# Dense attention, sparse top-32 attention and two expert layers over 2048 tokens

A Trainium2 kernel in Tile, and a series of changes to it. Each change is traced through the code, then its result is given.

`run` walks 32 units, each one pair of heads by 512 queries. `by_query` finds the row maxima, `by_key` exponentiates the scores less the maximum, `mean` accumulates the weighted rows of `ckv` in PSUM, and `divide`, `scale` and `project` normalise the result and add it to `xr[g]`. Once the eight units of a group are projected, the generator `follow` carries that group through an expert layer, sparse attention with gathered rows and a second expert layer; `advance` interleaves it with the units still to come. Tiles share a few slots per tag, and tracked accesses order writers and readers across engines. `keep_in_program_order` additionally holds an instruction behind one issued on its engine before the call; the kernel makes that call directly after issuing a gather, a multiply of `rotate` in `attend`, the reciprocal in `scale`, or the `preload_act_table_set` in `attention1`.

## The inputs

The reference program's inputs, by name, type and shape:

~~~text
L0_attn_x: float32 [1, 2048, 128]
L0_attn_w_down_q: float32 [64, 128]
L0_attn_w_down_kv: float32 [64, 128]
L0_attn_w_up_q: float32 [1024, 64]
L0_attn_w_up_k: float32 [1024, 64]
L0_attn_w_up_v: float32 [1024, 64]
L0_attn_w_out: float32 [128, 1024]
L0_attn_ln_scale: float32 [128]
L0_attn_ln_bias: float32 [128]
L0_ffn_Wg: float32 [16, 128]
L0_ffn_W1: float32 [16, 128, 128]
L0_ffn_b1: float32 [16, 128]
L0_ffn_W2: float32 [16, 128, 128]
L0_ffn_b2: float32 [16, 128]
L0_ffn_W3: float32 [16, 128, 128]
L0_ffn_b3: float32 [16, 128]
L1_attn_W_dkv: float32 [128, 32]
L1_attn_W_uk: float32 [32, 512]
L1_attn_W_uv: float32 [32, 512]
L1_attn_W_dq: float32 [128, 64]
L1_attn_W_uq: float32 [64, 512]
L1_attn_W_qr: float32 [64, 256]
L1_attn_W_kr: float32 [128, 32]
L1_attn_W_out: float32 [512, 128]
L1_attn_idx_wq: float32 [128, 256]
L1_attn_idx_wk: float32 [128, 64]
L1_attn_idx_w: float32 [4]
L1_attn_raw_delta: float32 [16]
L1_ffn_t_emb: float32 [4, 128]
L1_ffn_sw1: float32 [128, 256]
L1_ffn_sb1: float32 [256]
L1_ffn_sw3: float32 [128, 256]
L1_ffn_sb3: float32 [256]
L1_ffn_sw2: float32 [256, 128]
L1_ffn_sb2: float32 [128]
L1_ffn_w1: float32 [8, 128, 128]
L1_ffn_b1: float32 [8, 128]
L1_ffn_w2: float32 [8, 128, 128]
L1_ffn_b2: float32 [8, 128]
~~~

## The kernel

This version passes the check below. Parts that the changes do not touch are left out, as marked.

~~~python
from contextlib import ExitStack
import concourse.bass as bass
import concourse.tile as tile
from concourse import bass_utils, mybir
from concourse.masks import make_identity
F32 = mybir.dt.float32
U32 = mybir.dt.uint32
BF16 = mybir.dt.bfloat16
AF = mybir.ActivationFunctionType
ALU = mybir.AluOpType
AX = mybir.AxisListType
PSUM = bass.MemoryType.PSUM
DRAM = bass.MemoryType.DRAM
P = 128
T = 2048
NT = T // P
C = 128
EPS = 1e-5
NH0, DH0 = 16, 64
NE0, NG0 = 16, 4
NH1, RK, LW = 8, 32, 64
DC1 = 32
SCALE1 = (64 + 32) ** -0.5
GONE = -3.39e38
AHEAD = -3.0e38
NK = 80 + 128
NE1 = 8
CHOSEN = [((11 * r) % NE1, (11 * r + 7919) % NE1) for r in range(8)]
NA = 2 * NT + 1
URGENT = 500
PACE = 1.2
def bcast(ap, axis, n):
    shape = list(ap.shape)
    return ap.unsqueeze(axis).to_broadcast(shape[:axis] + [n] + shape[axis:])
def rsqrt(nc, pool, v, tag):
    shape = list(v.shape)
    g = pool.tile(shape, U32, tag=tag + "g", name=tag + "g")
    r = pool.tile(shape, F32, tag=tag + "r", name=tag + "r")
    w = pool.tile(shape, F32, tag=tag + "w", name=tag + "w")
    nc.vector.tensor_scalar(g, v.bitcast(U32), 1, None, ALU.logical_shift_right)
    nc.vector.tensor_scalar(r.bitcast(U32), g, -1.0, 1597463007.0, ALU.mult, ALU.add)
    for _ in range(4):
        nc.vector.tensor_tensor(w, r, r, ALU.mult)
        nc.vector.scalar_tensor_tensor(w, w, -0.5, v, ALU.mult, ALU.mult)
        nc.vector.scalar_tensor_tensor(r, w, 1.5, r, ALU.add, ALU.mult)
    return r
def layernorm(nc, pool, src, dst, tag):
    nt = src.shape[1]
    st = pool.tile([P, nt, 6], F32, tag=tag + "st", name=tag + "st")
    mv = pool.tile([P, nt, 2], F32, tag=tag + "mv", name=tag + "mv")
# ... lines 51 to 53 left out
    v = pool.tile([P, nt], F32, tag=tag + "v", name=tag + "v")
    nc.vector.tensor_scalar(v, mv[:, :, 1], EPS, None, ALU.add)
    r = rsqrt(nc, pool, v, tag)
    for n in range(nt):
        nc.vector.tensor_scalar(
            dst[:, n, :], src[:, n, :], mv[:, n, 0:1], r[:, n : n + 1], ALU.subtract, ALU.mult
        )
def softplus(nc, pool, out, src, one, tag):
    a = pool.tile(list(out.shape), F32, tag=tag + "a", name=tag + "a", bufs=1)
    nc.scalar.activation(a, src, AF.Abs)
    nc.scalar.activation(a, a, AF.Exp, scale=-1.0)
    nc.scalar.activation(a, a, AF.Ln, bias=one)
    nc.vector.scalar_tensor_tensor(out, src, 0.0, a, ALU.max, ALU.add)
def rotate(nc, eng, pool, out1, out2, mu, cos, sin, tag, bufs=None, keep=None):
    shape = list(mu.shape)
    c = pool.tile(shape, F32, tag=tag + "c", name=tag + "c", bufs=bufs)
    s = pool.tile(shape, F32, tag=tag + "s", name=tag + "s", bufs=bufs)
    first = eng.tensor_tensor(c, mu, bcast(cos, 2, 2), ALU.mult)
    if keep is not None:
        keep(first)
    second = eng.tensor_tensor(s, mu, bcast(sin, 2, 2), ALU.mult)
    if keep is not None:
        keep(second)
    eng.tensor_tensor(out1, c[:, :, 0, :], s[:, :, 1, :], ALU.subtract)
    eng.tensor_tensor(out2, s[:, :, 0, :], c[:, :, 1, :], ALU.add)
class Program:
    def __init__(self, ctx, tc, a, out):
        self.ctx, self.tc, self.nc, self.a, self.out = ctx, tc, tc.nc, a, out
        nc = self.nc
        self.cp = ctx.enter_context(tc.tile_pool(name="const", bufs=1))
        self.dp = ctx.enter_context(tc.tile_pool(name="dram", bufs=1, space=DRAM))
        self.ps_s = ctx.enter_context(tc.tile_pool(name="ps", bufs=2, space=PSUM))
        self.ps_o = ctx.enter_context(tc.tile_pool(name="po", bufs=1, space=PSUM))
        self.ps_x = ctx.enter_context(tc.tile_pool(name="px", bufs=3, space=PSUM))
        self.ident = self.cp.tile([P, P], F32, tag="ident", name="ident")
        make_identity(nc, self.ident)
        self.one = self.cp.tile([P, 1], F32, tag="one", name="one")
        nc.vector.memset(self.one, 1.0)
        self.w = {}
    def load(self, name, shape, pool=None):
        t = (pool or self.cp).tile(shape, F32, tag=name, name=name + "_sb")
        self.nc.sync.dma_start(t, self.a[name])
        self.w[name] = t
        return t
    def x(self, name, shape=(P, 4, P), dtype=F32):
        return self.ps_x.tile(list(shape), dtype, tag="x", name=name)
    def transposed(self, src, dst, name):
        pt = self.x(name)
        for j in range(4):
            self.nc.tensor.transpose(pt[:, j, :], src[:, j, :], self.ident)
        self.nc.scalar.copy(dst, pt.rearrange("p a b -> p (a b)"))
    def prologue(self):
        tc, nc, a, ident = self.tc, self.nc, self.a, self.ident
        self.xr = [self.cp.tile([P, 4, C], F32, tag=f"xr{g}", name=f"xr{g}") for g in range(4)]
# ... lines 108 to 110 left out
        wp = self.ctx.enter_context(tc.tile_pool(name="a_w", bufs=1))
        self.keys = ExitStack()
        kp = self.keys.enter_context(tc.tile_pool(name="a_k", bufs=1, side="right"))
        prep = ExitStack()
        pp = prep.enter_context(tc.tile_pool(name="a_prep", bufs=1, side="right"))
# ... lines 116 to 118 left out
        self.cs_k = kp.tile([P, 2, T], F32, tag="csk", name="csk")
        for g in range(4):
            cols = slice(512 * g, 512 * g + 512)
            nc.sync.dma_start(self.cs_k[:, :, cols], a["cs0"][:, :, cols])
        self.wq = self.load("wuq", [P, 1024], wp)
        wv = self.load("wuv", [P, 8, 64], pp)
        wo = self.load("wo", [P, 8, 128], pp)
        self.ones = wp.tile([P, 64], F32, tag="ones", name="ones")
        nc.vector.memset(self.ones, 1.0)
        self.onesb = wp.tile([P, P], BF16, tag="onesb", name="onesb")
        nc.vector.memset(self.onesb, 1.0)
        self.identb = wp.tile([P, P], BF16, tag="identb", name="identb")
        nc.vector.tensor_copy(self.identb, ident)
        self.msps = []
        for i in range(2):
            msp = wp.tile([P, 4, 2, 64], BF16, tag=f"msp{i}", name=f"msp{i}")
            nc.vector.memset(msp, 0.0)
            self.msps.append(msp)
        hT = pp.tile([P, T], F32, tag="hT", name="hT")
        self.cq = wp.tile([P, T], F32, tag="cqd", name="cqd")
        self.ck = kp.tile([P, T], F32, tag="ckd", name="ckd")
        self.ckv = wp.tile([P, NT, 64], F32, tag="ckv", name="ckv")
        for g in range(4):
            cols = slice(512 * g, 512 * g + 512)
            xn = pp.tile([P, 4, C], F32, tag="xn", name=f"xn{g}", bufs=2)
            layernorm(nc, pp, self.xr[g], xn, "ln0")
            nc.gpsimd.tensor_tensor(self.xr[g], self.xr[g], xn, ALU.add)
            hn = pp.tile([P, 4, C], F32, tag="hn", name=f"hn{g}", bufs=2)
# ... lines 147 to 153 left out
            ps = self.ps_s.tile([P, 2, 512], F32, tag="ps", name=f"ps_c{g}")
# ... lines 155 to 160 left out
            for j in range(4):
                n = 4 * g + j
                nc.tensor.matmul(pc[:, j, :], hT[:, n * P : n * P + P], wd[:, 128:192], start=True, stop=True)
            nc.scalar.copy(self.ckv[:, 4 * g : 4 * g + 4, :], pc)
        self.wvo = wp.tile([P, 8, C], F32, tag="wvo", name="wvo")
        for par in range(2):
            rows = slice(64 * par, 64 * par + 64)
            for h in range(2):
                pv = self.x(f"ps_vo{par}_{h}")
# ... lines 170 to 175 left out
        self.kd = [self.dp.tile([P, T], F32, tag=f"kd{pr}", name=f"kd{pr}") for pr in range(8)]
        self.kst = kp
        self.qk = self.ctx.enter_context(tc.tile_pool(name="a_qk", bufs=3))
        self.ep = self.ctx.enter_context(tc.tile_pool(name="a_e", bufs=6))
        self.am = self.ctx.enter_context(tc.tile_pool(name="a_sm", bufs=2))
        self.qs, self.ms, self.mrows, self.pos = {}, {}, {}, {}
        self.accs, self.outs, self.pts, self.kcs, self.csq = {}, {}, {}, {}, {}
    UNITS = [(pr, g) for g in range(4) for pr in range(8)]
    HALVES = (slice(0, 64), slice(64, P))
    def rope(self, pr, which, g):
        nc = self.nc
        cols = slice(512 * g, 512 * g + 512)
        if which == "q":
            src, w = self.cq, self.wq
            if g not in self.csq:
                self.csq[g] = self.qk.tile([P, 2, 512], F32, tag="csq", name=f"csq{g}", bufs=1)
                nc.sync.dma_start(self.csq[g], self.a["cs0"][:, :, cols])
            cs = self.csq[g]
            dst = self.qs[(pr, g)] = self.qk.tile([P, 512], F32, tag="q", name=f"q{pr}_{g}", bufs=4)
        else:
            src, w, cs = self.ck, self.wk, self.cs_k[:, :, cols]
            dst = self.kst.tile([P, 512], F32, tag="kst", name=f"kst{pr}_{g}", bufs=2)
        ps = self.ps_s.tile([P, 2, 512], F32, tag="ps", name=f"ps_{which}{pr}_{g}")
        for i, rows in enumerate(self.HALVES):
            nc.tensor.matmul(
                ps[:, i, :], w[rows, 128 * pr : 128 * pr + 128], src[rows, cols], start=True, stop=True
            )
        t = self.ep.tile([P, 2, 512], F32, tag="e", name=f"t_{which}{pr}_{g}")
        nc.vector.tensor_tensor(t, ps, cs, ALU.mult)
        nc.gpsimd.tensor_tensor(dst, t[:, 0, :], t[:, 1, :], ALU.add)
        if which == "k":
            nc.sync.dma_start(self.kd[pr][:, cols], dst)
    def keys_of(self, u, c, side):
        pr = self.UNITS[u][0]
        t = self.kcs[(u, c, side)] = self.qk.tile([P, 512], F32, tag="k" + side, name=f"k{side}{u}_{c}")
        self.nc.sync.dma_start(t, self.kd[pr][:, 512 * c : 512 * c + 512])
    def by_query(self, u, i):
        nc = self.nc
        kc, qt = divmod(i, 4)
        if i == 0:
            self.ms[u] = self.am.tile([P, 4, 4, 2], F32, tag="mx", name=f"mx{u}")
        q, k = self.qs[self.UNITS[u]], self.kcs[(u, kc, "a")]
        ps = self.ps_s.tile([P, 2, 512], F32, tag="ps", name=f"pa{u}_{i}")
        for h, rows in enumerate(self.HALVES):
            nc.tensor.matmul(ps[:, h, :], q[rows, qt * P : qt * P + P], k[rows, :], start=True, stop=True)
        with self.tc.high_priority(URGENT):
            nc.vector.tensor_reduce(self.ms[u][:, qt, kc, :], ps, axis=AX.X, op=ALU.max)
    def negate(self, u):
        nc = self.nc
        m = self.am.tile([P, 4, 2], F32, tag="m", name=f"m{u}")
        r = self.am.tile([P, 4, 2], F32, tag="r", name=f"r{u}")
        msp = self.msps[u % 2]
        nc.vector.tensor_reduce(m, self.ms.pop(u).rearrange("p q c h -> p q h c"), axis=AX.X, op=ALU.max)
        nc.vector.tensor_scalar(m, m, -1.0, None, ALU.mult)
        nc.vector.tensor_copy(msp[:, :, :, 0], m)
        nc.vector.tensor_tensor(r, m, msp[:, :, :, 0], ALU.subtract)
        nc.vector.tensor_copy(msp[:, :, :, 1], r)
        nc.vector.tensor_tensor(msp[:, :, :, 2], r, msp[:, :, :, 1], ALU.subtract)
    def turn(self, u):
        nc = self.nc
        pm = self.x(f"pt{u}", dtype=BF16)
        for qt in range(4):
            nc.tensor.transpose(
                pm[:, qt, :], self.msps[u % 2][:, qt, :, :].rearrange("p a b -> p (a b)"), self.identb
            )
        self.mrows[u] = self.am.tile([P, 512], BF16, tag="mrow", name=f"mrow{u}")
        nc.scalar.copy(self.mrows[u], pm.rearrange("p a b -> p (a b)"))
    def by_key(self, u, kb):
        nc = self.nc
        q, k, mrow = self.qs[self.UNITS[u]], self.kcs[(u, kb // 4, "b")], self.mrows[u]
        c = slice(P * (kb % 4), P * (kb % 4) + P)
        ps = self.ps_s.tile([P, 2, 512], F32, tag="ps", name=f"pb{u}_{kb}")
        for h, rows in enumerate(self.HALVES):
            nc.tensor.matmul(ps[:, h, :], k[rows, c], q[rows, :], start=True, stop=False)
        for h, rows in enumerate(self.HALVES):
            nc.tensor.matmul(ps[:, h, :], self.onesb[rows, :], mrow[rows, :], start=False, stop=True)
        e = self.pts[(u, kb)] = self.ep.tile([P, 2, 512], F32, tag="e", name=f"e{u}_{kb}")
        with self.tc.high_priority(URGENT):
            nc.scalar.activation(e, ps, AF.Exp, scale=DH0**-0.5)
        dve = kb % 3 == 2
        eng, tag = (nc.vector, "ad") if dve else (nc.gpsimd, "ap")
        if kb in (1, 5):
            first = self.pts[(u, 0 if kb == 1 else 2)]
            acc = self.accs[(u, dve)] = self.am.tile([P, 2, 512], F32, tag=tag, name=f"{tag}{u}", bufs=1 + (not dve))
            eng.tensor_tensor(acc, first, e, ALU.add)
        elif kb not in (0, 2):
            acc = self.accs[(u, dve)]
            eng.tensor_tensor(acc, acc, e, ALU.add)
    def mean(self, u, kb):
        nc = self.nc
        if kb == 0:
            self.pos[u] = self.ps_o.tile([P, 512], F32, tag="po", name=f"po{u}")
        e = self.pts[(u, kb)]
        for h, cols in enumerate(self.HALVES):
            nc.tensor.matmul(
                self.pos[u][cols, :], self.ckv[:, kb, :], e[:, h, :], start=(kb == 0), stop=(kb == NT - 1)
            )
        if kb == NT - 1:
            o = self.outs[u] = self.am.tile([P, 512], F32, tag="o", name=f"o{u}", bufs=1)
            nc.scalar.copy(o, self.pos.pop(u))
            for i in range(NT):
                del self.pts[(u, i)]
    def divide(self, u):
        nc = self.nc
        pm = self.x(f"psu{u}", [P, 512])
        for i, dve in enumerate((True, False)):
            acc = self.accs.pop((u, dve))
            for h, cols in enumerate(self.HALVES):
                nc.tensor.matmul(pm[cols, :], self.ones, acc[:, h, :], start=(i == 0), stop=(i == 1))
        self.sums = self.am.tile([P, 512], F32, tag="rs", name=f"rs{u}", bufs=1)
        nc.scalar.copy(self.sums, pm)
    def scale(self, u, j):
        nc = self.nc
        o, c = self.outs[u], slice(P * j, P * j + P)
        self.tc.keep_in_program_order(nc.vector.reciprocal(self.sums[:, c], self.sums[:, c]))
        nc.vector.tensor_tensor(o[:, c], o[:, c], self.sums[:, c], ALU.mult)
    def project(self, u):
        nc = self.nc
        pr, g = self.UNITS[u]
        o = self.outs.pop(u)
        pm = self.x(f"pp{u}")
        for j in range(4):
            nc.tensor.matmul(pm[:, j, :], o[:, P * j : P * j + P], self.wvo[:, pr, :], start=True, stop=True)
        nc.vector.tensor_tensor(self.xr[g], self.xr[g], pm, ALU.add)
    def run(self):
        self.prologue()
# ... lines 302 to 304 left out
        NU = len(self.UNITS)
        BEHIND = 5
# ... lines 307 to 309 left out
        def advance(us):
            nonlocal stream, owed
            if stream is None:
                return
            owed += us * PACE
            while owed > 0 and stream is not None:
                cost = next(stream, None)
                if cost is None:
                    stream = None
                else:
                    owed -= cost
        for s in range(4 * NU + BEHIND + 5):
            u, j = divmod(s, 4)
            ub, jb = divmod(s - BEHIND, 4)
            um, jm = divmod(s - BEHIND - 1, 4)
            if u < NU and j == 0 and u + 1 < NU:
                self.rope(self.UNITS[u + 1][0], "q", self.UNITS[u + 1][1])
            if u + 1 < 8:
                self.rope(u + 1, "k", j)
            if s == 4 * 8:
                self.keys.close()
            if s + 2 < 4 * NU:
                self.keys_of((s + 2) // 4, (s + 2) % 4, "a")
            sb = s + 2 - BEHIND
            if 0 <= sb < 4 * NU:
                self.keys_of(sb // 4, sb % 4, "b")
            for i in range(4):
                if u < NU:
                    self.by_query(u, 4 * j + i)
                advance(1.0)
                if 0 <= ub < NU:
                    self.by_key(ub, 4 * jb + i)
                if jm == 1 and 0 <= um - 1 < NU:
                    self.scale(um - 1, i)
                advance(1.0)
            if u < NU and j == 3:
                self.negate(u)
            if jm == 0 and 0 <= um - 1 < NU:
                self.divide(um - 1)
            for i in range(4):
                if 0 <= um < NU:
                    self.mean(um, 4 * jm + i)
                if i % 2 == 1:
                    advance(2.0)
            if u < NU and j == 3:
                self.turn(u)
            if jm == 2 and 0 <= um - 1 < NU:
                self.project(um - 1)
                if um % 8 == 0:
                    if stream is not None:
                        for _ in stream:
                            pass
                    stream, owed = self.follow(um // 8 - 1), 0.0
        if stream is not None:
            for _ in stream:
                pass
    def tables(self, pp):
        tc, nc, w = self.tc, self.nc, self.w
        for name, shape in (
            ("wg", [P, NE0]), ("b13", [P, 2, NE0]), ("b2", [P, 512]), ("first4", [P, 4, 4]),
            ("first16", [P, 16, 16]), ("wck", [P, 64]), ("wdq1", [P, 64]), ("iwq", [P, 256]),
            ("iwk", [P, 128]), ("iw", [P, 4]), ("vmask", [P, 2, P]), ("sb", [P, 5]),
            ("eb", [P, 2, 2, 8]),
        ):
            self.load(name, shape)
        for name, shape in (
            ("wuqT", [P, 4, 64]), ("wukT", [P, 4, 32]), ("wuvT", [P, 4, 32]), ("wout", [P, 4, C]),
            ("rd", [P, 16]), ("tab1", [P, 2, NA, 16]), ("smask", [P, 2, 2, NK]),
        ):
            self.load(name, shape, pp)
        self.smask = self.cp.tile([P, 2, 2, NK], BF16, tag="smask_b", name="smask_b")
        nc.vector.tensor_copy(self.smask, w["smask"])
        wq = self.wq1 = self.cp.tile([64, NH1, 64], F32, tag="wq1", name="wq1")
        nc.sync.dma_start(wq[:, :, 32:64], self.a["wqr"])
        self.hb = self.cp.tile([P, NE0 + 2], F32, tag="hb", name="hb")
        nc.vector.tensor_scalar(self.hb[:, 0:NE0], w["b13"][:, 0, :], 0.5, None, ALU.mult)
        nc.vector.tensor_scalar(self.hb[:, NE0:], w["sb"][:, 0:2], 0.5, None, ALU.mult)
        half = self.cp.tile([P, 1], F32, tag="half", name="half")
        nc.vector.tensor_scalar(half, w["sb"][:, 4:5], 0.5, None, ALU.mult)
        self.ob = self.cp.tile([P, 8], F32, tag="ob", name="ob")
        nc.vector.tensor_tensor(self.ob, w["eb"][:, 1, 0, :], w["eb"][:, 1, 1, :], ALU.add)
        nc.vector.tensor_scalar(self.ob, self.ob, 0.25, half, ALU.mult, ALU.add)
        PI = 3.14159265358979
        LIM = 3.141592
        sg = pp.tile([P, 16], F32, tag="sg", name="sg")
        nc.scalar.activation(sg, w["rd"], AF.Sigmoid)
        ar = pp.tile([P, 2, 16], F32, tag="ar", name="ar")
        nc.vector.tensor_scalar(ar[:, 0, :], sg, 2 * PI, -PI, ALU.mult, ALU.add)
        nc.vector.tensor_scalar(ar[:, 1, :], sg, PI, None, ALU.mult)
        nc.vector.tensor_scalar(ar, ar, LIM, -LIM, ALU.min, ALU.max)
        sd = pp.tile([P, 2, 16], F32, tag="sd", name="sd")
        nc.scalar.activation(sd, ar, AF.Sin)
        cd = pp.tile([P, 16], F32, tag="cd", name="cd")
        nc.vector.tensor_tensor(cd, sd[:, 1, :], sd[:, 1, :], ALU.mult)
        nc.vector.tensor_scalar(cd, cd, -2.0, 1.0, ALU.mult, ALU.add)
        cs = self.cs = self.cp.tile([P, 2, NA, 16], F32, tag="cs", name="cs")
        tab = w["tab1"]
        tt = [pp.tile([P, 2, NA, 16], F32, tag=f"tt{i}", name=f"tt{i}") for i in range(2)]
# ... lines 408 to 414 left out
        wvo = self.wvo1 = self.cp.tile([32, NH1, C], F32, tag="wvo1", name="wvo1")
# ... lines 416 to 425 left out
        self.table = self.dp.tile([T, 64], F32, tag="table", name="table")
        self.kT = self.cp.tile([P, T], F32, tag="kT", name="kT")
        self.kiT = self.cp.tile([P, T], F32, tag="kiT", name="kiT")
    def follow(self, g):
        for stage in (self.experts0, self.attention1, self.experts1):
            with ExitStack() as sc:
                yield from stage(sc, g)
    def weights(self, pool, i, name):
        t = pool.tile([P, 3, P], F32, tag="wx", name=name)
        self.nc.sync.dma_start(t, self.a["wx"][:, i])
        return t
    def experts0(self, sc, g):
        nc, w, xr = self.nc, self.w, self.xr[g]
        sm = sc.enter_context(self.tc.tile_pool(name="b_sm", bufs=1, side="right"))
        hp = sc.enter_context(self.tc.tile_pool(name="b_h", bufs=2, side="right"))
        wp = sc.enter_context(self.tc.tile_pool(name="b_w", bufs=4, side="right"))
        wx = [self.weights(wp, e, f"wb{g}_{e}") for e in range(2)]
        xn = sm.tile([P, 4, C], F32, tag="xn", name=f"xn1_{g}")
        layernorm(nc, sm, xr, xn, "ln1")
        yield 5.0
        xT = sm.tile([P, 512], F32, tag="xT", name=f"xT1_{g}")
# ... lines 447 to 451 left out
        s = sm.tile([P, 4, NE0], F32, tag="s", name=f"gs{g}")
# ... lines 453 to 457 left out
        def below(v, n, first, k, tag):
            shape = [P, 4, n, n]
            gt = sm.tile(shape, F32, tag="gt", name=f"gt{tag}{g}")
            eq = sm.tile(shape, F32, tag="eq", name=f"eq{tag}{g}")
# ... lines 462 to 467 left out
            rank = sm.tile([P, 4, n], F32, tag="rank" + tag, name=f"rank{tag}{g}")
# ... lines 469 to 471 left out
        gm = sm.tile([P, 4, NG0], F32, tag="gm", name=f"gm{g}")
# ... lines 473 to 476 left out
        goff = sm.tile([P, 4, NG0], F32, tag="goff", name=f"goff{g}")
        nc.vector.tensor_scalar(goff, gsel, 1.0, None, ALU.subtract)
        ms = sm.tile([P, 4, NE0], F32, tag="ms", name=f"ms{g}")
# ... lines 480 to 484 left out
        we = sm.tile([P, 4, 32], F32, tag="we", name=f"we{g}")
        wh = sm.tile([P, 4, NE0], F32, tag="wh", name=f"wh{g}")
        nc.vector.memset(we, 0.0)
        nc.vector.tensor_tensor(we[:, :, 0:NE0], s, esel, ALU.mult)
        ws = sm.tile([P, 4], F32, tag="ws", name=f"ws{g}")
        wr = sm.tile([P, 4], F32, tag="wr", name=f"wr{g}")
# ... lines 491 to 498 left out
        wt = sm.tile([P, P], F32, tag="wt", name=f"wt{g}")
# ... lines 500 to 523 left out
    def hidden(self, pool, wx, xT, b1, hb1, b3, name):
# ... lines 525 to 528 left out
        th = pool.tile([P, 512], F32, tag="th", name="th" + name)
        z = pool.tile([P, 512], F32, tag="z", name="z" + name)
        nc.scalar.activation(th, p1, AF.Tanh, scale=0.5, bias=hb1)
        nc.scalar.activation(z, p1, AF.Identity, bias=b1)
        h = pool.tile([P, 512], F32, tag="h", name="h" + name)
# ... lines 534 to 536 left out
    def attention1(self, sc, g):
# ... lines 538 to 540 left out
        st = sc.enter_context(tc.tile_pool(name="c_st", bufs=1, side="right"))
        cols = slice(512 * g, 512 * g + 512)
        cqT = st.tile([64, 512], F32, tag="cqT", name=f"cqT1_{g}")
        qiT = [st.tile([P, 512], F32, tag=f"qiT{i}", name=f"qiT{g}_{i}") for i in range(2)]
        with ExitStack() as prep:
            pp = prep.enter_context(tc.tile_pool(name="c_prep", bufs=1, side="right"))
            xn = pp.tile([P, 4, C], F32, tag="xn", name=f"xn2_{g}")
            layernorm(nc, pp, xr, xn, "ln2")
            yield 5.0
            xT = pp.tile([P, 512], F32, tag="xT", name=f"xT2_{g}")
# ... lines 551 to 555 left out
            kg = pp.tile([P, 4, 64], F32, tag="kg", name=f"kg{g}")
# ... lines 557 to 572 left out
            kl = pp.tile([P, 4, 2, 64], F32, tag="kl", name=f"kl{g}")
# ... lines 574 to 582 left out
            for j in range(4):
                nc.tensor.transpose(pt[:, j, :], kl[:, j, :, :].rearrange("p a b -> p (a b)"), ident)
            nc.scalar.copy(kT[:, cols], pt.rearrange("p a b -> p (a b)"))
            yield 1.0
        sm = sc.enter_context(tc.tile_pool(name="c_sm", bufs=2, side="right"))
        gathers = []
        def pay(us):
            for _ in range(min(len(gathers), max(1, round(us / 1.8)))):
                gathers.pop(0)()
            return us
        def index_scores(n):
            width = 64 + 128 * n
            q = slice(P * (n % 4), P * (n % 4) + P)
            v = sm.tile([P, T - 64], F32, tag="v", name=f"v{n}", bufs=1)
            for lo in range(0, width, 512):
                hi = min(lo + 512, width)
                for h in range(4):
                    rows = slice(64 * (h % 2), 64 * (h % 2) + 64)
                    pi = self.x(f"pi{n}_{lo}_{h}", [P, 512])
                    nc.tensor.matmul(pi[:, : hi - lo], qiT[h // 2][rows, q], kiT[rows, lo:hi], start=True, stop=True)
                    if h == 0:
                        nc.vector.tensor_scalar(v[:, lo:hi], pi[:, : hi - lo], 0.0, w["iw"][:, 0:1], ALU.max, ALU.mult)
                    else:
                        rl = sm.tile([P, 512], F32, tag="rl", name=f"rl{n}_{lo}_{h}")
# ... lines 607 to 620 left out
        def choose(n):
            v = self.v
            us = v.shape[1] / 950 + 0.1
            ix = sm.tile([P, RK], U32, tag="ix", name=f"ix{n}")
            ixT = sm.tile([P, RK], U32, tag="ixT", name=f"ixT{n}")
            kv = sm.tile([P, RK, 64], F32, tag="kv", name=f"kv{n}")
            for r in range(RK // 8):
                m8 = sm.tile([P, 8], F32, tag="m8", name=f"m8_{n}_{r}")
                nc.vector.max(m8, v)
                yield pay(us)
                nc.vector.max_index(ix[:, 8 * r : 8 * r + 8], m8, v)
                yield pay(us)
                if r < RK // 8 - 1:
                    nc.vector.match_replace(v, m8, v, GONE)
                    yield pay(us)
            nc.vector.transpose(ixT, ix)
            def gather(g):
                def go():
                    tc.keep_in_program_order(
                        nc.gpsimd.indirect_dma_start(
                            out=kv[:, 2 * (g % 16) + g // 16, :], out_offset=None, in_=table[0 : P * (n + 1), :],
                            in_offset=bass.IndirectOffsetOnAxis(ap=ixT[:, g : g + 1], axis=0),
                        )
                    )
                return go
            assert not gathers
            gathers.extend(gather(g) for g in range(32))
            cl = sm.tile([80, 8, 32], F32, tag="cl", name=f"cl{n}", bufs=2)
            for i in range(8):
                lo = max(n * P + 16 * i - 64, 0)
                nc.sync.dma_start(cl[:, i, :], table[lo : lo + 80, 0:32])
            self.kv, self.cl = kv, cl
        def queries(n):
            pq = self.x(f"pq{n}", [P, NH1, 64])
            q = slice(P * (n % 4), P * (n % 4) + P)
            nc.tensor.matmul(
                pq.rearrange("p a b -> p (a b)"), cqT[:, q], self.wq1.rearrange("p a b -> p (a b)"),
                start=True, stop=True,
            )
            qq = [
                sm.tile([P, 1024], F32, tag="w4", name=f"qq{n}_{i}").rearrange("p (h b d) -> p h b d", h=NH1, b=2)
                for i in range(2)
            ]
            mu = sm.tile([P, NH1, 32], F32, tag="mu", name=f"mu{n}", bufs=1)
            for i in range(2):
                nc.scalar.copy(qq[i][:, :, 0, 0:32], pq[:, :, 0:32])
            softplus(nc, sm, mu, pq[:, :, 32:64], self.one, "spq")
            yield pay(3.0)
            m4 = mu.rearrange("p h (a b) -> p h a b", a=2)
            for i, at in ((0, n), (1, NT + n)):
                q = qq[i][:, :, 0, :]
                rotate(
                    nc, nc.vector, sm, q[:, :, 32:48], q[:, :, 48:64], m4,
                    bcast(cs[:, 0, at, :], 1, NH1), bcast(cs[:, 1, at, :], 1, NH1), "rq", 1,
                )
                nc.scalar.copy(qq[i][:, :, 1, :], q)
                yield pay(1.5)
            qT = []
            for i in range(2):
                t = sm.tile([P, P, NH1], F32, tag=f"qT{i}", name=f"qT{n}_{i}", bufs=1)
                for h in range(2):
                    pt = self.x(f"ptq{n}_{i}_{h}")
                    for j in range(4):
                        nc.tensor.transpose(
                            pt[:, j, :], qq[i][:, 4 * h + j, :, :].rearrange("p a b -> p (a b)"), ident
                        )
                    nc.scalar.copy(t[:, :, 4 * h : 4 * h + 4], pt.rearrange("p h q -> p q h"))
                    yield pay(1.0)
                qT.append(t.rearrange("p q h -> p (q h)"))
            self.qT = qT
        def attend(n, kv, cl, qs, ql):
            for i in range(2):
                half = kv[:, 16 * i : 16 * i + 16, 32:64]
                rotate(
                    nc, nc.vector, sm, half[:, :, 0:16], half[:, :, 16:32],
                    half.rearrange("p r (a b) -> p r a b", a=2),
                    bcast(cs[:, 0, 2 * NT, :], 1, 16), bcast(cs[:, 1, 2 * NT, :], 1, 16), "rg", 1,
                    tc.keep_in_program_order,
                )
                yield pay(2.0)
            kr = sm.tile([P, 16, P], F32, tag="w8", name=f"kr{n}", bufs=1)
            for q in range(4):
                pt = self.x(f"ptr{n}_{q}")
                for j in range(4):
                    s = 2 * (4 * q + j)
                    nc.tensor.transpose(pt[:, j, :], kv[:, s : s + 2, :].rearrange("p a b -> p (a b)"), ident)
                nc.scalar.copy(kr[:, 4 * q : 4 * q + 4, :], pt)
                yield pay(0.8)
            e = sm.tile([P, 8, NK], F32, tag="e1", name=f"e1_{n}", bufs=1)
            mx = sm.tile([P, 8], F32, tag="mx", name=f"mx1_{n}")
            su = sm.tile([P, 8], F32, tag="su", name=f"su1_{n}")
            ri = sm.tile([P, 8], F32, tag="ri", name=f"ri1_{n}")
            for b in range(4):
                rows = slice(64 * (b // 2), 64 * (b // 2) + 64)
                pl = self.x(f"pl{n}_{b}", [P, 2, NK])
                nc.tensor.matmul(
                    pl.rearrange("p a b -> p (a b)"), self.identb,
                    self.smask[:, 1 if n == 0 and b < 2 else 0].rearrange("p a b -> p (a b)"),
                    start=True, stop=False,
                )
                for c in range(2):
                    i = 2 * b + c
                    lo = max(n * P + 16 * i - 64, 0)
                    nc.tensor.matmul(
                        pl[:, c, 0:80], ql[rows, i * P : i * P + P], kT[rows, lo : lo + 80], start=False, stop=False
# ... lines 726 to 734 left out
                m2 = mx[:, 2 * b : 2 * b + 2]
                nc.vector.tensor_reduce(m2, pl, axis=AX.X, op=ALU.max)
                nc.vector.tensor_scalar(m2, m2, -SCALE1, None, ALU.mult)
                for c in range(2):
                    i = 2 * b + c
                    nc.scalar.activation(
                        e[:, i, :], pl[:, c, :], AF.Exp, scale=SCALE1, bias=mx[:, i : i + 1],
                        accum_out=su[:, i : i + 1],
                    )
                yield pay(1.5)
            nc.vector.reciprocal(ri, su)
            nc.vector.tensor_tensor(e, e, bcast(ri, 2, NK), ALU.mult)
            yield pay(2.0)
            eT = sm.tile([P, 16, P], F32, tag="w8", name=f"eT{n}", bufs=1).rearrange("p (k i) q -> p k i q", k=2)
            for k, (lo, hi) in enumerate(((0, 80), (80, NK))):
                for h in range(2):
                    pt = self.x(f"pte{n}_{k}_{h}")
                    for j in range(4):
                        nc.tensor.transpose(pt[: hi - lo, j, :], e[:, 4 * h + j, lo:hi], ident)
                    nc.scalar.copy(eT[: hi - lo, k, 4 * h : 4 * h + 4, :], pt[: hi - lo])
                    yield pay(0.8)
            po = self.x(f"po1_{n}", [P, 2, P])
# ... lines 757 to 771 left out
            lt = sm.tile([P, 1024], F32, tag="w4", name=f"lt{n}")[0:32].rearrange("p (h q) -> p h q", h=NH1)
# ... lines 773 to 796 left out
    def experts1(self, sc, g):
        nc, w, xr = self.nc, self.w, self.xr[g]
        sm = sc.enter_context(self.tc.tile_pool(name="d_sm", bufs=1, side="right"))
        wp = sc.enter_context(self.tc.tile_pool(name="d_w", bufs=10, side="right"))
        wx = [self.weights(wp, NE0 + i, f"wd{g}_{i}") for i in range(10)]
        xn = sm.tile([P, 4, C], F32, tag="xn", name=f"xn3_{g}")
        layernorm(nc, sm, xr, xn, "ln3")
        yield 5.0
        xT = sm.tile([P, 8, 64], F32, tag="xT", name=f"xT3_{g}")
# ... lines 806 to 823 left out
        for k in range(2):
# ... lines 825 to 827 left out
            t = sm.tile([P, 8, 64], F32, tag=f"ge{k}", name=f"ge{g}_{k}")
# ... lines 829 to 843 left out
        yT = sm.tile([P, 64, 8], F32, tag="yT", name=f"yT{g}")
# ... lines 845 to 852 left out
        o = sm.tile([P, 4, C], F32, tag="o", name=f"o{g}")
# ... lines 854 to 856 left out
def tile_kernel(tc, a, out):
    with ExitStack() as ctx:
        Program(ctx, tc, a, out).run()
def layouts(i):
# ... lines 861 to 879 left out
    c["cs0"] = np.tile(np.stack([cs, sg], axis=1), (2, 1, 1)).astype(f)
# ... lines 881 to 900 left out
    def pairs(m):
        return m.reshape(4, P, m.shape[1]).transpose(1, 0, 2)
# ... lines 903 to 947 left out
def kernel(**inputs):
# ... lines 949 to 954 left out
    aps = {
        k: nc.dram_tensor(f"in_{k}", v.shape, mybir.dt.from_np(v.dtype), kind="ExternalInput").ap()
        for k, v in arrays.items()
    }
    out = nc.dram_tensor("out_0", (T, C), F32, kind="ExternalOutput").ap()
# ... lines 960 to 964 left out
~~~

## The check

Each version is built for the chip and then run in the instruction-level simulator with its race detector on. The run must end, and the outputs must be finite and agree with the reference within bounds. A version can fail by a data race (a PSUM bank conflict among them), a semaphore race, a deadlock, NaN or inf, wrong values, a read of memory that it has not written, or a refusal by the build. The simulator fills memory that was never written with NaN and refuses most reads of bytes that still belong to an earlier tile. Tile gives a tile its slot at its first write; tiles of one tag take their slots in the order in which the code first writes them, while other ready work may be reordered; a deadlock over slots is found when the kernel is built.

## Change 1, to the kernel above

~~~diff
--- before.py
+++ after.py
@@ -27,7 +27,6 @@
 NE1 = 8
 CHOSEN = [((11 * r) % NE1, (11 * r + 7919) % NE1) for r in range(8)]
 NA = 2 * NT + 1
-URGENT = 500
 PACE = 1.2
 def bcast(ap, axis, n):
     shape = list(ap.shape)
@@ -59,21 +58,17 @@
             dst[:, n, :], src[:, n, :], mv[:, n, 0:1], r[:, n : n + 1], ALU.subtract, ALU.mult
         )
 def softplus(nc, pool, out, src, one, tag):
-    a = pool.tile(list(out.shape), F32, tag=tag + "a", name=tag + "a", bufs=1)
+    a = pool.tile(list(out.shape), F32, tag=tag + "a", name=tag + "a")
     nc.scalar.activation(a, src, AF.Abs)
     nc.scalar.activation(a, a, AF.Exp, scale=-1.0)
     nc.scalar.activation(a, a, AF.Ln, bias=one)
     nc.vector.scalar_tensor_tensor(out, src, 0.0, a, ALU.max, ALU.add)
-def rotate(nc, eng, pool, out1, out2, mu, cos, sin, tag, bufs=None, keep=None):
+def rotate(nc, eng, pool, out1, out2, mu, cos, sin, tag, bufs=None):
     shape = list(mu.shape)
     c = pool.tile(shape, F32, tag=tag + "c", name=tag + "c", bufs=bufs)
     s = pool.tile(shape, F32, tag=tag + "s", name=tag + "s", bufs=bufs)
-    first = eng.tensor_tensor(c, mu, bcast(cos, 2, 2), ALU.mult)
-    if keep is not None:
-        keep(first)
-    second = eng.tensor_tensor(s, mu, bcast(sin, 2, 2), ALU.mult)
-    if keep is not None:
-        keep(second)
+    eng.tensor_tensor(c, mu, bcast(cos, 2, 2), ALU.mult)
+    eng.tensor_tensor(s, mu, bcast(sin, 2, 2), ALU.mult)
     eng.tensor_tensor(out1, c[:, :, 0, :], s[:, :, 1, :], ALU.subtract)
     eng.tensor_tensor(out2, s[:, :, 0, :], c[:, :, 1, :], ALU.add)
 class Program:
@@ -218,8 +213,7 @@
         ps = self.ps_s.tile([P, 2, 512], F32, tag="ps", name=f"pa{u}_{i}")
         for h, rows in enumerate(self.HALVES):
             nc.tensor.matmul(ps[:, h, :], q[rows, qt * P : qt * P + P], k[rows, :], start=True, stop=True)
-        with self.tc.high_priority(URGENT):
-            nc.vector.tensor_reduce(self.ms[u][:, qt, kc, :], ps, axis=AX.X, op=ALU.max)
+        nc.vector.tensor_reduce(self.ms[u][:, qt, kc, :], ps, axis=AX.X, op=ALU.max)
     def negate(self, u):
         nc = self.nc
         m = self.am.tile([P, 4, 2], F32, tag="m", name=f"m{u}")
@@ -250,8 +244,7 @@
         for h, rows in enumerate(self.HALVES):
             nc.tensor.matmul(ps[:, h, :], self.onesb[rows, :], mrow[rows, :], start=False, stop=True)
         e = self.pts[(u, kb)] = self.ep.tile([P, 2, 512], F32, tag="e", name=f"e{u}_{kb}")
-        with self.tc.high_priority(URGENT):
-            nc.scalar.activation(e, ps, AF.Exp, scale=DH0**-0.5)
+        nc.scalar.activation(e, ps, AF.Exp, scale=DH0**-0.5)
         dve = kb % 3 == 2
         eng, tag = (nc.vector, "ad") if dve else (nc.gpsimd, "ap")
         if kb in (1, 5):
@@ -282,13 +275,12 @@
             acc = self.accs.pop((u, dve))
             for h, cols in enumerate(self.HALVES):
                 nc.tensor.matmul(pm[cols, :], self.ones, acc[:, h, :], start=(i == 0), stop=(i == 1))
-        self.sums = self.am.tile([P, 512], F32, tag="rs", name=f"rs{u}", bufs=1)
-        nc.scalar.copy(self.sums, pm)
-    def scale(self, u, j):
-        nc = self.nc
-        o, c = self.outs[u], slice(P * j, P * j + P)
-        self.tc.keep_in_program_order(nc.vector.reciprocal(self.sums[:, c], self.sums[:, c]))
-        nc.vector.tensor_tensor(o[:, c], o[:, c], self.sums[:, c], ALU.mult)
+        o = self.outs[u]
+        for j in range(4):
+            c = slice(P * j, P * j + P)
+            rs = self.am.tile([P, P], F32, tag="rs", name=f"rs{u}_{j}")
+            nc.vector.reciprocal(rs, pm[:, c])
+            nc.vector.tensor_tensor(o[:, c], o[:, c], rs, ALU.mult)
     def project(self, u):
         nc = self.nc
         pr, g = self.UNITS[u]
@@ -339,8 +331,6 @@
                 advance(1.0)
                 if 0 <= ub < NU:
                     self.by_key(ub, 4 * jb + i)
-                if jm == 1 and 0 <= um - 1 < NU:
-                    self.scale(um - 1, i)
                 advance(1.0)
             if u < NU and j == 3:
                 self.negate(u)
@@ -695,7 +685,6 @@
                     nc, nc.vector, sm, half[:, :, 0:16], half[:, :, 16:32],
                     half.rearrange("p r (a b) -> p r a b", a=2),
                     bcast(cs[:, 0, 2 * NT, :], 1, 16), bcast(cs[:, 1, 2 * NT, :], 1, 16), "rg", 1,
-                    tc.keep_in_program_order,
                 )
                 yield pay(2.0)
             kr = sm.tile([P, 16, P], F32, tag="w8", name=f"kr{n}", bufs=1)
~~~

The change drops the raised priorities and the program-order pins on `rotate` and the reciprocal, gives the `softplus` scratch its pool's default buffer count, and moves the division from `scale` into `divide`, reading `pm` directly. Two things are to be checked: whether every `px` slot still comes free for its next writer with `pm` read on VectorE, and whether `outs[u]` is complete at `divide` and fully scaled before `project`.

In `divide`, four matmuls fill `pm` and four VectorE reciprocals read it, 128 columns each. The Trainium skill's page "PSUM — Partial Sum Buffer" lets VectorE take one tensor input from PSUM, and each reciprocal has one. Its result goes to one of two `rs` slots, returned by the `tensor_tensor` on the next line. All of this is issued in one call with no `advance` inside, so a later `px` tile that needs the slot of `pm` waits for reciprocals issued before it.

`mean` writes `o` whole by `nc.scalar.copy(o, self.pos.pop(u))` at `jm == 3`. `divide` follows one step later at `jm == 0`, its slices cover 4 × 128 = 512 columns, and `project` comes at `jm == 2`. Tracked accesses to `o` keep that order.

The second `softplus` buffer in `queries` costs 8 × 32 × 4 = 1024 bytes per partition; `rs` shrinks from 2048 bytes to 2 × 512, so the two pools together stay the same size. Without pins, the writers of `rgc` and `rgs` still wait for their slot only on the previous `rotate`, issued earlier.

Verdict: it passes the check.

Result: the version passed the check.

## Change 2, to the kernel above

~~~diff
--- before.py
+++ after.py
@@ -27,7 +27,6 @@
 NE1 = 8
 CHOSEN = [((11 * r) % NE1, (11 * r + 7919) % NE1) for r in range(8)]
 NA = 2 * NT + 1
-URGENT = 500
 PACE = 1.2
 def bcast(ap, axis, n):
     shape = list(ap.shape)
@@ -64,18 +63,15 @@
     nc.scalar.activation(a, a, AF.Exp, scale=-1.0)
     nc.scalar.activation(a, a, AF.Ln, bias=one)
     nc.vector.scalar_tensor_tensor(out, src, 0.0, a, ALU.max, ALU.add)
-def rotate(nc, eng, pool, out1, out2, mu, cos, sin, tag, bufs=None, keep=None):
+def rotate(nc, eng, pool, out1, out2, mu, cos, sin, tag, bufs=None):
     shape = list(mu.shape)
     c = pool.tile(shape, F32, tag=tag + "c", name=tag + "c", bufs=bufs)
     s = pool.tile(shape, F32, tag=tag + "s", name=tag + "s", bufs=bufs)
     first = eng.tensor_tensor(c, mu, bcast(cos, 2, 2), ALU.mult)
-    if keep is not None:
-        keep(first)
-    second = eng.tensor_tensor(s, mu, bcast(sin, 2, 2), ALU.mult)
-    if keep is not None:
-        keep(second)
+    eng.tensor_tensor(s, mu, bcast(sin, 2, 2), ALU.mult)
     eng.tensor_tensor(out1, c[:, :, 0, :], s[:, :, 1, :], ALU.subtract)
     eng.tensor_tensor(out2, s[:, :, 0, :], c[:, :, 1, :], ALU.add)
+    return first
 class Program:
     def __init__(self, ctx, tc, a, out):
         self.ctx, self.tc, self.nc, self.a, self.out = ctx, tc, tc.nc, a, out
@@ -218,8 +214,7 @@
         ps = self.ps_s.tile([P, 2, 512], F32, tag="ps", name=f"pa{u}_{i}")
         for h, rows in enumerate(self.HALVES):
             nc.tensor.matmul(ps[:, h, :], q[rows, qt * P : qt * P + P], k[rows, :], start=True, stop=True)
-        with self.tc.high_priority(URGENT):
-            nc.vector.tensor_reduce(self.ms[u][:, qt, kc, :], ps, axis=AX.X, op=ALU.max)
+        nc.vector.tensor_reduce(self.ms[u][:, qt, kc, :], ps, axis=AX.X, op=ALU.max)
     def negate(self, u):
         nc = self.nc
         m = self.am.tile([P, 4, 2], F32, tag="m", name=f"m{u}")
@@ -250,8 +245,7 @@
         for h, rows in enumerate(self.HALVES):
             nc.tensor.matmul(ps[:, h, :], self.onesb[rows, :], mrow[rows, :], start=False, stop=True)
         e = self.pts[(u, kb)] = self.ep.tile([P, 2, 512], F32, tag="e", name=f"e{u}_{kb}")
-        with self.tc.high_priority(URGENT):
-            nc.scalar.activation(e, ps, AF.Exp, scale=DH0**-0.5)
+        nc.scalar.activation(e, ps, AF.Exp, scale=DH0**-0.5)
         dve = kb % 3 == 2
         eng, tag = (nc.vector, "ad") if dve else (nc.gpsimd, "ap")
         if kb in (1, 5):
@@ -287,7 +281,7 @@
     def scale(self, u, j):
         nc = self.nc
         o, c = self.outs[u], slice(P * j, P * j + P)
-        self.tc.keep_in_program_order(nc.vector.reciprocal(self.sums[:, c], self.sums[:, c]))
+        nc.vector.reciprocal(self.sums[:, c], self.sums[:, c])
         nc.vector.tensor_tensor(o[:, c], o[:, c], self.sums[:, c], ALU.mult)
     def project(self, u):
         nc = self.nc
@@ -691,11 +685,12 @@
         def attend(n, kv, cl, qs, ql):
             for i in range(2):
                 half = kv[:, 16 * i : 16 * i + 16, 32:64]
-                rotate(
-                    nc, nc.vector, sm, half[:, :, 0:16], half[:, :, 16:32],
-                    half.rearrange("p r (a b) -> p r a b", a=2),
-                    bcast(cs[:, 0, 2 * NT, :], 1, 16), bcast(cs[:, 1, 2 * NT, :], 1, 16), "rg", 1,
-                    tc.keep_in_program_order,
+                tc.keep_in_program_order(
+                    rotate(
+                        nc, nc.vector, sm, half[:, :, 0:16], half[:, :, 16:32],
+                        half.rearrange("p r (a b) -> p r a b", a=2),
+                        bcast(cs[:, 0, 2 * NT, :], 1, 16), bcast(cs[:, 1, 2 * NT, :], 1, 16), "rg", 1,
+                    )
                 )
                 yield pay(2.0)
             kr = sm.tile([P, 16, P], F32, tag="w8", name=f"kr{n}", bufs=1)
~~~

The change removes both `high_priority` blocks and the pin on the reciprocal in `scale`, and in `attend` pins only the first multiply of each `rotate`. Two things are to be checked: whether the unpinned second multiply, which writes the one-buffer tag `rgs`, can always be scheduled without a slot cycle involving `kv`, and whether all four `scale` calls finish with `self.sums` before the next `divide` rewrites its single slot.

For `i = 0`, `rotate` issues four VectorE instructions: the multiply `first` into `c`, the multiply into `s`, the subtraction into `out1` and the addition into `out2`. `tc.keep_in_program_order` receives `first` only after `rotate` has returned, so the pin is laid when the other three stand ahead of the call. `first` must now follow the addition, yet the addition reads `c[:, :, 1, :]`, which `first` writes. Each waits for the other.

The unpinned multiply into `s` reads only `kv` and `cs`, so it is placed and takes the one `rgs` slot. That slot returns after the subtraction and the addition, and neither can be placed. For `i = 1` the multiply into `s` finds 1 of 1 slots held. The transposes of `kv` into `ptr` stand still too, and every `px` tile issued later stands behind them.

`self.sums` is in order by itself: one copy at `jm == 0`, four `scale` calls one step later, and the next `divide` three steps after those. The build ends in a deadlock at `rgs`.

Verdict: it deadlocks.

Result: the version deadlocked.

~~~text
DeadlockException: Deadlock detected!
Tile cl2_5798 (needed by I-5799, InstDMACopy from kernel.py::645) is waiting for a slot of tag 'cl' of pool 'c_sm' (bufs=2); all of that tag's slots are held by cl0_4715, cl1_5198.
Tile rgs_5221 (needed by I-5223, InstTensorTensor from kernel.py::71) is waiting for a slot of tag 'rgs' (without tag= or offset=, a tile's tag is its name) of pool 'c_sm' (bufs=1); all of that tag's slots are held by rgs_5208.
Tile ad12_5494 (needed by I-5495, InstTensorTensor from kernel.py::254) is waiting for a slot of tag 'ad' of pool 'a_sm' (bufs=1); all of that tag's slots are held by ad11_4936.
Tile csq3_10983 (needed by I-10984, InstDMACopy from kernel.py::188) is waiting for a slot of tag 'csq' of pool 'a_qk' (bufs=1); all of that tag's slots are held by csq2_6581.
[cut]
~~~

## Change 3, on top of change 1

~~~diff
--- before.py
+++ after.py
@@ -67,10 +67,11 @@
     shape = list(mu.shape)
     c = pool.tile(shape, F32, tag=tag + "c", name=tag + "c", bufs=bufs)
     s = pool.tile(shape, F32, tag=tag + "s", name=tag + "s", bufs=bufs)
-    eng.tensor_tensor(c, mu, bcast(cos, 2, 2), ALU.mult)
+    first = eng.tensor_tensor(c, mu, bcast(cos, 2, 2), ALU.mult)
     eng.tensor_tensor(s, mu, bcast(sin, 2, 2), ALU.mult)
     eng.tensor_tensor(out1, c[:, :, 0, :], s[:, :, 1, :], ALU.subtract)
     eng.tensor_tensor(out2, s[:, :, 0, :], c[:, :, 1, :], ALU.add)
+    return first
 class Program:
     def __init__(self, ctx, tc, a, out):
         self.ctx, self.tc, self.nc, self.a, self.out = ctx, tc, tc.nc, a, out
@@ -275,12 +276,13 @@
             acc = self.accs.pop((u, dve))
             for h, cols in enumerate(self.HALVES):
                 nc.tensor.matmul(pm[cols, :], self.ones, acc[:, h, :], start=(i == 0), stop=(i == 1))
-        o = self.outs[u]
-        for j in range(4):
-            c = slice(P * j, P * j + P)
-            rs = self.am.tile([P, P], F32, tag="rs", name=f"rs{u}_{j}")
-            nc.vector.reciprocal(rs, pm[:, c])
-            nc.vector.tensor_tensor(o[:, c], o[:, c], rs, ALU.mult)
+        self.sums = pm
+    def scale(self, u, j):
+        nc = self.nc
+        o, c = self.outs[u], slice(P * j, P * j + P)
+        rs = self.am.tile([P, P], F32, tag="rs", name=f"rs{u}_{j}")
+        nc.vector.reciprocal(rs, self.sums[:, c])
+        nc.vector.tensor_tensor(o[:, c], o[:, c], rs, ALU.mult)
     def project(self, u):
         nc = self.nc
         pr, g = self.UNITS[u]
@@ -331,6 +333,8 @@
                 advance(1.0)
                 if 0 <= ub < NU:
                     self.by_key(ub, 4 * jb + i)
+                if jm == 1 and 0 <= um - 1 < NU:
+                    self.scale(um - 1, i)
                 advance(1.0)
             if u < NU and j == 3:
                 self.negate(u)
@@ -681,10 +685,12 @@
         def attend(n, kv, cl, qs, ql):
             for i in range(2):
                 half = kv[:, 16 * i : 16 * i + 16, 32:64]
-                rotate(
-                    nc, nc.vector, sm, half[:, :, 0:16], half[:, :, 16:32],
-                    half.rearrange("p r (a b) -> p r a b", a=2),
-                    bcast(cs[:, 0, 2 * NT, :], 1, 16), bcast(cs[:, 1, 2 * NT, :], 1, 16), "rg", 1,
+                tc.keep_in_program_order(
+                    rotate(
+                        nc, nc.vector, sm, half[:, :, 0:16], half[:, :, 16:32],
+                        half.rearrange("p r (a b) -> p r a b", a=2),
+                        bcast(cs[:, 0, 2 * NT, :], 1, 16), bcast(cs[:, 1, 2 * NT, :], 1, 16), "rg", 1,
+                    )
                 )
                 yield pay(2.0)
             kr = sm.tile([P, 16, P], F32, tag="w8", name=f"kr{n}", bufs=1)
~~~

The change splits the division again into `divide` and a later `scale` that reads the PSUM tile `pm` through `self.sums`, and pins the first multiply of each `rotate` in `attend`. Two things are to be checked: whether the three `px` slots suffice while `pm` stays live across the `advance` calls before its last `scale`, and whether the pinned multiply and the pinned gathers admit an order without a deadlock.

`divide` leaves the sums in PSUM by `self.sums = pm`, and `scale` reads them in the following step. Nine `advance` calls lie between `divide` and the fourth `scale`: two in the `mean` loop and seven in the loop over `i`. For that span `pm` holds one of three `px` slots. A stream tile such as `ptr{n}_{q}` is filled by four transposes and emptied by one copy before its `yield`, so the two other slots serve it, and this place closes no circle.

In `attend`, `rotate` issues `first` into `c`, then the multiply into `s`, the subtraction and the addition. The pin is called on `first` after all four are issued, which puts `first` behind the addition. The addition reads `c`, which only `first` writes, so neither can be placed, and the subtraction, which reads `c` too, waits with them. The pinned gathers do not enter this circle.

The multiply into `s` is free, runs, and takes the single `rgs` slot, which only the subtraction and addition can return. The multiply into `s` for `i = 1` waits on 1 of 1. The `ptr` transposes never start, and the `px` tiles behind them stop the units: deadlock.

Verdict: it deadlocks.

Result: the version deadlocked.

~~~text
DeadlockException: Deadlock detected!
Tile cl2_5822 (needed by I-5823, InstDMACopy from kernel.py::645) is waiting for a slot of tag 'cl' of pool 'c_sm' (bufs=2); all of that tag's slots are held by cl0_4735, cl1_5220.
Tile rgs_5243 (needed by I-5245, InstTensorTensor from kernel.py::71) is waiting for a slot of tag 'rgs' (without tag= or offset=, a tile's tag is its name) of pool 'c_sm' (bufs=1); all of that tag's slots are held by rgs_5230.
Tile ad12_5516 (needed by I-5517, InstTensorTensor from kernel.py::254) is waiting for a slot of tag 'ad' of pool 'a_sm' (bufs=1); all of that tag's slots are held by ad11_4956.
Tile csq3_11025 (needed by I-11026, InstDMACopy from kernel.py::188) is waiting for a slot of tag 'csq' of pool 'a_qk' (bufs=1); all of that tag's slots are held by csq2_6607.
[cut]
~~~

## Change 4, to the kernel above

~~~diff
--- before.py
+++ after.py
@@ -27,7 +27,6 @@
 NE1 = 8
 CHOSEN = [((11 * r) % NE1, (11 * r + 7919) % NE1) for r in range(8)]
 NA = 2 * NT + 1
-URGENT = 500
 PACE = 1.2
 def bcast(ap, axis, n):
     shape = list(ap.shape)
@@ -71,9 +70,7 @@
     first = eng.tensor_tensor(c, mu, bcast(cos, 2, 2), ALU.mult)
     if keep is not None:
         keep(first)
-    second = eng.tensor_tensor(s, mu, bcast(sin, 2, 2), ALU.mult)
-    if keep is not None:
-        keep(second)
+    eng.tensor_tensor(s, mu, bcast(sin, 2, 2), ALU.mult)
     eng.tensor_tensor(out1, c[:, :, 0, :], s[:, :, 1, :], ALU.subtract)
     eng.tensor_tensor(out2, s[:, :, 0, :], c[:, :, 1, :], ALU.add)
 class Program:
@@ -218,8 +215,7 @@
         ps = self.ps_s.tile([P, 2, 512], F32, tag="ps", name=f"pa{u}_{i}")
         for h, rows in enumerate(self.HALVES):
             nc.tensor.matmul(ps[:, h, :], q[rows, qt * P : qt * P + P], k[rows, :], start=True, stop=True)
-        with self.tc.high_priority(URGENT):
-            nc.vector.tensor_reduce(self.ms[u][:, qt, kc, :], ps, axis=AX.X, op=ALU.max)
+        nc.vector.tensor_reduce(self.ms[u][:, qt, kc, :], ps, axis=AX.X, op=ALU.max)
     def negate(self, u):
         nc = self.nc
         m = self.am.tile([P, 4, 2], F32, tag="m", name=f"m{u}")
@@ -250,8 +246,7 @@
         for h, rows in enumerate(self.HALVES):
             nc.tensor.matmul(ps[:, h, :], self.onesb[rows, :], mrow[rows, :], start=False, stop=True)
         e = self.pts[(u, kb)] = self.ep.tile([P, 2, 512], F32, tag="e", name=f"e{u}_{kb}")
-        with self.tc.high_priority(URGENT):
-            nc.scalar.activation(e, ps, AF.Exp, scale=DH0**-0.5)
+        nc.scalar.activation(e, ps, AF.Exp, scale=DH0**-0.5)
         dve = kb % 3 == 2
         eng, tag = (nc.vector, "ad") if dve else (nc.gpsimd, "ap")
         if kb in (1, 5):
@@ -287,7 +282,7 @@
     def scale(self, u, j):
         nc = self.nc
         o, c = self.outs[u], slice(P * j, P * j + P)
-        self.tc.keep_in_program_order(nc.vector.reciprocal(self.sums[:, c], self.sums[:, c]))
+        nc.vector.reciprocal(self.sums[:, c], self.sums[:, c])
         nc.vector.tensor_tensor(o[:, c], o[:, c], self.sums[:, c], ALU.mult)
     def project(self, u):
         nc = self.nc
~~~

The change removes both `high_priority` blocks, the pin on the reciprocal in `scale`, and the `keep` call on the second multiply in `rotate`. Two things are to be checked: whether the scheduler can place the unpinned multiply into `s` without a cycle over the slots of `rgs` and `kv`, and whether the one-buffer `self.sums` is read by every `scale` of its unit before the next `divide` writes it.

`keep(first)` is called directly after the multiply into `c`, before the multiply into `s` is issued, so the pin holds `first` only behind earlier instructions. The multiply into `s` may run before `first`; it reads `kv` and `cs` and takes the one `rgs` slot. The subtraction and addition then need `first`, which waits for nothing issued after it, and they return both slots. For its slots the next `rotate` waits for exactly those two. The pinned gathers are issued by `pay`, outside `rotate`, and look backwards in the same way. The diff therefore only takes waits away, each tag is still filled in code order, and no circle over `rgs` and `kv` forms.

`divide` writes `self.sums` by one `nc.scalar.copy` at `jm == 0`. The four `scale` calls come one step later, each inverting its own 128 columns and multiplying `o` by them. The next `divide` is three steps after those, and its copy waits until the four multiplies have read the one `rs` slot. Each multiply depends on its reciprocal through the same columns, so the pin was not needed for the value. The raised priorities only ranked ready instructions.

Verdict: it passes the check.

Result: the version passed the check.

## Change 5, to the kernel above

~~~diff
--- before.py
+++ after.py
@@ -636,11 +636,9 @@
             nc.vector.transpose(ixT, ix)
             def gather(g):
                 def go():
-                    tc.keep_in_program_order(
-                        nc.gpsimd.indirect_dma_start(
-                            out=kv[:, 2 * (g % 16) + g // 16, :], out_offset=None, in_=table[0 : P * (n + 1), :],
-                            in_offset=bass.IndirectOffsetOnAxis(ap=ixT[:, g : g + 1], axis=0),
-                        )
+                    nc.gpsimd.indirect_dma_start(
+                        out=kv[:, 2 * (g % 16) + g // 16, :], out_offset=None, in_=table[0 : P * (n + 1), :],
+                        in_offset=bass.IndirectOffsetOnAxis(ap=ixT[:, g : g + 1], axis=0),
                     )
                 return go
             assert not gathers
@@ -695,7 +693,6 @@
                     nc, nc.vector, sm, half[:, :, 0:16], half[:, :, 16:32],
                     half.rearrange("p r (a b) -> p r a b", a=2),
                     bcast(cs[:, 0, 2 * NT, :], 1, 16), bcast(cs[:, 1, 2 * NT, :], 1, 16), "rg", 1,
-                    tc.keep_in_program_order,
                 )
                 yield pay(2.0)
             kr = sm.tile([P, 16, P], F32, tag="w8", name=f"kr{n}", bufs=1)
~~~

The change takes `keep_in_program_order` off the indirect gathers in `choose` and off both multiplies of `rotate` in `attend`, leaving it on the reciprocal in `scale`. Two things are to be checked: whether the scheduler can order the gathers and the `rgc` and `rgs` writers without a deadlock over slots, and whether every gather into `kv` is ordered before the `rotate` and the transposes that read it.

In `rotate`, the two multiplies write `c` and `s`, and the subtraction and the addition read them and return the single `rgc` and `rgs` slots. For its slots the next `rotate` waits only for those two reads, issued earlier. The 32 gathers of one `n` write rows `2 * (g % 16) + g // 16`, each of 0 to 31 once, so any order among them serves. The pinned kernel passes, and it had to place each gather and multiply behind an instruction issued before it on its engine, with two `kv` slots, so a schedule exists with the pins. Tags are filled in code order either way, so dropping pins only takes waits away and closes no circle. The reciprocal's pin is laid on the instruction just issued and points backwards too.

`gathers.pop(0)()` in `pay` still issues each gather at its old place. No pin laid on the instruction just issued can make a read wait for a write issued after it, so in the passing kernel all 32 already stood ahead of `attend`'s reads, and the diff moves none. The skill's page "DMA: Bandwidth & Descriptors" gives completion semaphores, not queue order, as the guarantee. The tracked write to `kv` makes the multiplies and the transposes wait for exactly that.

Verdict: it passes the check.

Result: the version passed the check.
